# A change to a kernel

A Trainium2 kernel in raw Bass. Each change is traced through the code before it is run; then its result is given, and at the end why.

## The inputs

From the reference program:

~~~python
kernel_name = 'mk_perceiver_d1_seqx_r2_71a59c'
~~~

The reference program's inputs, by name, type and shape:

~~~text
x: float32 [16, 64, 1024]
ctx_2048: float32 [16, 1601, 1024]
L0_xattn_conv_w: float32 [64, 64]
L0_xattn_conv_b: float32 [64]
L0_xattn_bn_gamma: float32 [64]
L0_xattn_bn_beta: float32 [64]
L0_attn_Wq: float32 [1024, 1024]
L0_attn_Wk: float32 [1024, 1024]
L0_attn_Wv: float32 [1024, 1024]
L0_attn_Wo: float32 [1024, 1024]
L0_attn_lambda_q1: float32 [64]
L0_attn_lambda_k1: float32 [64]
L0_attn_lambda_q2: float32 [64]
L0_attn_lambda_k2: float32 [64]
L0_attn_g: float32 [128]
L0_ffn_W1: float32 [4096, 1024]
L0_ffn_b1: float32 [4096]
L0_ffn_W2: float32 [1024, 4096]
L0_ffn_b2: float32 [1024]
~~~

## The kernel

This version passes the check below. Parts that the changes do not touch are left out, as marked.

~~~python
from contextlib import ExitStack
import math
import numpy as np
import concourse.bass as bass
from concourse import mybir
F32 = mybir.dt.float32
F16 = mybir.dt.float16
ALU = mybir.AluOpType
ACT = mybir.ActivationFunctionType
AX = mybir.AxisListType
RED = bass.bass_isa.ReduceOp
P = 128
B, C, N = 16, 64, 1024
M = 1601
NT = B * C // P
NC = N // P
BANK = 512
MT = (M + P - 1) // P
TAIL = M - (MT - 1) * P
TM = 7
TW = TM * P
AW = P + 2
SLOTS = 8
N_GROUPS = ((7, 8), (9, 10), (11, 12), (0, 1, 2, 3), (4, 5, 6))
PV_GROUPS = N_GROUPS
LAST_GROUPS = ((0, 1, 2, 3), (6, 7, 8), (9, 10), (4, 5), (11, 12))
G = len(N_GROUPS)
UNITS = ((7, 8, 9), (10, 11, 0), (12,), (1, 2, 3), (4, 5, 6))
LAST_UNITS = ((0, 1, 2), (3, 6, 7), (8, 9, 10), (4, 5, 11), (12,))
U = len(UNITS)
SINGLES = [(mt, half) for mt in range(TM, MT) for half in range(2)]
PAIRS = SINGLES[:2] + [("wide", c) for c in range(NC)] + SINGLES[-2:]
E = len(PAIRS)
assert len(SINGLES) == E
H = 8
D = 64
HID = 4096
HC = HID // P
LO0 = 26
WT = HID * N // P // 1024
WH = WT // H
SCANS_V = 48
EPS = 1e-5
LAMBDA_INIT = 0.8 - 0.6 * math.exp(-0.3 * 12)
X_SCALE = 1024.0
H_RANGE = 32000.0
ROUND = 1.5 * 2.0 ** 23
QMAX = 7.0
Q_ACT = (2, 4, 6, 7)
H_ORDER = [(hc, j) for j in range(2) for hc in range(4)] + [(hc, j) for hc in range(4, HC) for j in range(2)]
# ... lines 51 to 53 left out
def t2_at(hc):
    last = H_ORDER.index((hc, 1))
    first = H_ORDER.index((hc - 1, 1)) + 1 if hc else 0
    return [T2_AFTER[u] for u in H_ORDER[first:last + 1] if u in T2_AFTER]
C_ID, C_PAIR, C_MASK, C_W = 0, P, 2 * P, 2 * P + D
def constants():
    c = np.zeros((P, C_W), np.float32)
    i = np.arange(P)
    c[:, C_ID:C_ID + P] = np.eye(P)
    c[:, C_PAIR:C_PAIR + P] = 0.5 * (i[:, None] % C == i[None, :] % C)
    c[:, C_MASK:C_MASK + D] = np.where(np.arange(D)[None, :] <= i[:, None] % C, 0.0, -1e30)
    return c
def build(nc, x, ctx, ctxT_in, small_w, wqk, wv, wo, lambdas, w1t, w2t, b2, consts, out):
    with ExitStack() as stack:
        sem = lambda name: stack.enter_context(nc.semaphore(name))
        BASE = nc.sbuf_base + (-nc.sbuf_base) % 32
        def sb(name, shape, at, dt=F32):
            return nc.alloc_sbuf_tensor_at(name, shape, dt, offset=BASE + at)
        KB = 1024
        ctx_sb = sb("ctx_sb", [P, MT, 2, N], 0)
        ctxT = sb("ctxT", [P, SLOTS, 2, TW], 104 * KB)
        stg = sb("stg", [P, 2, 2, BANK], 160 * KB)
        x_t = sb("x_t", [P, N], 168 * KB)
        x1s = sb("x1s", [P, 2, N], 172 * KB)
        x1T = sb("x1T", [P, 2, NC, P], 180 * KB)
        prob = sb("prob", [P, M], 188 * KB)
        attnT = sb("attnT", [P, MT, P], 188 * KB + 6432)
        lam_sb = sb("lam_sb", [P, 4 * D + 8], 205600)
        bn = sb("bn", [P, NT, 2, 6], 206656)
        conv_s = sb("conv_s", [P, AW], 207040)
        xo = sb("xo", [P, NT, N], 0)
# ... lines 85 to 117 left out
        def small(name, shape):
            n = 4 * int(np.prod(shape[1:]))
            t = sb(name, shape, at[0])
            at[0] += n + (-n) % 32
            return t
# ... lines 123 to 149 left out
        ident = cst[:, C_ID:C_ID + P]
        ps = stack.enter_context(nc.psum_tensor("ps", [P, 8 * BANK], F32))
        bank = lambda k, n=BANK: ps[:, k * BANK:k * BANK + n]
        n_dram = nc.dram_tensor("n_dram", [NT, P, N], F32).ap()
        t1_dram = nc.dram_tensor("t1_dram", [N, HID], F16).ap()
        t2_dram = nc.dram_tensor("t2_dram", [HID, N], F16).ap()
# ... lines 156 to 165 left out
        def pick(t, i):
            return t[:, bass.ds(i, 1), :].rearrange("p a n -> p (a n)")
# ... lines 168 to 171 left out
        ctxT_used = sem("ctxT_used")
# ... lines 173 to 175 left out
        act_tr, dve_tr = sem("act_tr"), sem("dve_tr")
        act_tr_out, dve_tr_out = sem("act_tr_out"), sem("dve_tr_out")
        e_done = sem("e_done")
        nmax_ready, exp_done, aug_ready = sem("nmax_ready"), sem("exp_done"), sem("aug_ready")
        at_ready, at_out = sem("at_ready"), sem("at_out")
        pv_done, pv_half, cv_free = sem("pv_done"), sem("pv_half"), sem("cv_free")
        n_in = sem("n_in")
        bn_st, bn_part, bn_avg, bn_ready = sem("bn_st"), sem("bn_part"), sem("bn_avg"), sem("bn_ready")
# ... lines 184 to 211 left out
        def apart(eng):
            eng.sem_inc(passed, 1)
        class Own:
            def __init__(self, eng, s, start=0):
                self.eng, self.s, self.start, self.n = eng, s, start, 0
            def done(self, ins):
                ins.then_inc(self.s, 1)
                self.n += 1
                self.eng.wait_ge(self.s, self.start + self.n)
        def pairs(p):
            return SINGLES if p == 0 else PAIRS
        def pair_no(p, e):
            return 1 + (E + 1) * p + e
        def width(mt):
            return P if mt < MT - 1 else TAIL
        def unit_slots(units):
            order = [mt for u in units for mt in u]
            return {mt: s for s, mt in enumerate(order)}
        def unit_bank(u):
            return (6, 7, 2, 3, 6)[u]
        block = stack.enter_context(nc.Block())
        @block.sync
        def _(sp):
            sp.dma_start(x_t[:, :], x_v[0]).then_inc(x_in, 16)
            sp.dma_start(cst[:, :], consts).then_inc(cst_in, 16)
            def load_T(q, chunks):
                for c in chunks:
                    k = NC * q + c
                    if k >= SLOTS:
                        sp.wait_ge(ctxT_used, k - SLOTS + 1)
                    sp.dma_start(ctxT[:, k % SLOTS, :, :], ctxT_in[q, c]).then_inc(ctxT_got[k % SLOTS], 16)
            def load_N(q, g):
                m0, m1 = N_GROUPS[g][0], N_GROUPS[g][-1] + 1
                full = min(m1, MT - 1)
                sp.dma_start(ctx_sb[:, m0:full, :, :], ctx[q, m0 * P:full * P].rearrange("(t p) b n -> p t b n", p=P))\
                  .then_inc(ctx_in[g], 16)
                if m1 == MT:
                    sp.dma_start(ctx_sb[0:TAIL, MT - 1, :, :], ctx[q, full * P:M]).then_inc(ctx_in[g], 16)
            load_T(0, range(NC))
            for g in range(3):
                load_N(0, g)
            sp.dma_start(sw[:, :], small_w).then_inc(small_in, 16)
            sp.dma_start(lam_sb[:, 0:4 * D], lambdas.partition_broadcast(P)).then_inc(lam_in, 16)
            load_T(1, range(0, 4))
            load_N(0, 3)
            load_N(0, 4)
            load_T(1, range(4, NC))
            for p in range(NT - 1):
                if p + 2 < NT:
                    load_T(p + 2, range(0, 4))
                for g in range(G):
                    sp.wait_ge(pv_done, G * p + g + 1)
                    load_N(p + 1, g)
                if p + 2 < NT:
                    load_T(p + 2, range(4, NC))
            sp.wait_ge(ctxT_used, NC * NT)
            sp.wait_ge(n_stored, 16 * (NT - 1))
            sp.dma_start(tok[:, 0:NT - 1, :], n_dram[0:NT - 1].rearrange("t p n -> p t n")).then_inc(n_in, 16)
            sp.wait_ge(pv_done, G * NT - 4)
            for i in range(2):
                h4 = slice(4 * i, 4 * i + 4)
                sp.dma_start(xo[:, h4, :], x_v[h4].rearrange("t p n -> p t n")).then_inc(s_in[i], 16)
            sp.wait_ge(pv_done, G * NT - 2)
            sp.dma_start(wv_sb[:, :, :], wv.rearrange("(c p) n -> p c n", p=P)).then_inc(wv_in, 16)
            sp.wait_ge(pv_done, G * NT)
            def scan_load(n, buf):
                sp.dma_start(buf[:, n % 4, :], w_tile(n)).then_inc(scan_in[n % 4], 16)
            for n in range(4):
                scan_load(n, w_scan)
            for n in range(4, SCANS_V):
# ... lines 282 to 286 left out
                if n == 24:
                    sp.wait_ge(cv_free, 2 * NT)
                    for i in range(2):
                        sp.dma_start(w_buf[i][:, :], w_tile(i)).then_inc(w_in[i], 16)
            sp.wait_ge(xs_ready, NT)
            sp.dma_start(wo_sb[:, :, :], wo.rearrange("(c p) n -> p c n", p=P)).then_inc(wo_in, 16)
            def t1_turn(n):
                sp.wait_ge(t_ready, n + 1)
                sp.dma_start(t_v[0][:, n, :], t_out[:, n % 2, :]).then_inc(t_stored[n % 2], 16)
                if n + 2 < WT:
                    sp.wait_ge(t_counted, n + 1)
                    sp.dma_start(w_buf[n % 2][:, :], w_tile(n + 2)).then_inc(w_in[n % 2], 16)
# ... lines 299 to 321 left out
            def t2_turn(n):
                sp.wait_ge(t2_ready, n + 1)
                sp.dma_start(t_v[1][:, n, :], t2_out[:, n % 2, :]).then_inc(t2_stored[n % 2], 16)
                if n + 2 < WT:
                    sp.wait_ge(t2_counted, n + 1)
                    sp.dma_start(w2_buf[:, n % 2, :], w_tile(WT + n + 2)).then_inc(w2_in[n % 2], 16)
# ... lines 328 to 340 left out
            for n in range(8, 2 * HC):
                q, hc = n // HC, n % HC
                if q and 4 <= hc < 8:
                    sp.wait_ge(y_done, 8)
                else:
# ... lines 346 to 367 left out
        def _(act):
            A = act.activation
            def sqrt(n, view=slice(0, NT)):
                act.wait_ge(var_ready, n)
                A(rs[:, 1, view], rs[:, 0, view], ACT.Sqrt).then_inc(root_ready, 1)
            def load_x(q):
                act.wait_ge(x1s_ready, q)
                act.dma_start(x_t[:, :], x_v[q]).then_inc(x_in, 16)
            def put_x1T(q):
                n = pair_no(q - 1, E)
                act.wait_ge(act_tr, n + 1)
                A(flat(x1T[:, q % 2, 0:4, :]), bank(6), ACT.Copy).then_inc(act_tr_out, 1)
            sqrt(1, slice(0, 1))
            put_x1T(0)
            load_x(1)
            for p in range(NT):
                if p:
                    act.wait_ge(cv_free, 2 * p)
                    act.dma_start(n_dram[p - 1], x1s[:, (p - 1) % 2, :]).then_inc(n_stored, 16)
                for e, pair in enumerate(pairs(p)):
                    n = BANK if pair[0] == "wide" else 4 * width(pair[0])
                    if E * p + e >= 2:
                        act.wait_ge(e_done, E * p + e - 1)
                    act.wait_ge(act_tr, pair_no(p, e) + 1)
                    A(stg[:, e % 2, 0, 0:n], bank(6, n), ACT.Copy).then_inc(act_tr_out, 1)
                    if e == 2 and p + 1 < NT:
                        sqrt(p + 2, slice(0, 1))
                    if e == 8 and p + 2 < NT:
                        load_x(p + 2)
                if p + 1 < NT:
                    put_x1T(p + 1)
                ea = 4 * (p % 2)
                act.wait_ge(nmax_ready, p + 1)
                A(prob[:, 0:2 * BANK], ps[:, ea * BANK:(ea + 2) * BANK], ACT.Exp, bias=nmx[:, 0:1], accum_out=zs[:, 0:1])\
# ... lines 402 to 408 left out
            def relu(t):
                src = tok[:, t, :] if t < NT - 1 else x1s[:, 1, :]
                A(tok[:, t, :], src, ACT.Relu, bias=bnm[:, 7:8], scale=bnm[:, 6:7]).then_inc(relu_done, 1)
            def put_v(t, hf):
                act.wait_ge(v_done, 2 * t + hf + 1)
                A(v_all[:, t, hf * BANK:hf * BANK + BANK], bank(2 * (t % 2) + hf), ACT.Copy).then_inc(v_out, 1)
            relu(NT - 1)
            act.wait_ge(n_in, 16)
            relu(0)
            relu(1)
            for t in range(NT):
# ... lines 420 to 425 left out
                for j in range(2):
                    act.wait_ge(x2_tr, 2 * t + j + 1)
                    A(x2T[:, 4 * j:4 * j + 4, P * t:P * t + P], bank(4 + 2 * (t % 2) + j).rearrange("p (c n) -> p c n", n=P),
                      ACT.Copy).then_inc(x2_out, 1)
                if t >= 1:
                    put_v(t - 1, 1)
            put_v(NT - 1, 0)
            put_v(NT - 1, 1)
            def count(n):
                act.wait_ge(t_ready, n + 1)
                A(w_buf[n % 2][:, :], t_out[:, n % 2, :], ACT.Square, accum_out=wacc[:, 1, n:n + 1]).then_inc(t_counted, 1)
            def exps(h):
                act.wait_ge(sh_ready, h)
                A(flat4(sm[:, :, :, :]), flat4(sm[:, :, :, :]), ACT.Exp, scale=float(D) ** -0.5).then_inc(p_ready, 1)
            def put_aT(h):
                for j in range(2):
                    act.wait_ge(at_done, 2 * h + j - 1)
                    A(flat(aT[:, 4 * j:4 * j + 4, :]), bank(6 + j), ACT.Copy).then_inc(a_out, 1)
            def squares(h):
                act.wait_ge(o_done, h)
                if h > 1:
                    act.wait_ge(ot_done, 2 * h - 2)
                A(flat(o_sq[:, :, :]), ps[:, 4 * BANK:6 * BANK], ACT.Square).then_inc(sq_done, 1)
                act.wait_ge(var_ready, 2 * NT + 1 + h)
                A(rs[:, 1, :], rs[:, 0, :], ACT.Sqrt).then_inc(root_ready, 1)
            def put_oT(h):
                for j in range(2):
                    act.wait_ge(ot_done, 2 * h + j - 1)
                    A(oT[:, h - 1, j * BANK:j * BANK + BANK], bank(6 + j), ACT.Copy, scale=cols[:, 3:4]).then_inc(oT_out, 1)
            for h in range(H):
                if h:
                    exps(h)
                count(WH * h)
                for j in range(2):
                    act.wait_ge(q_done, 2 * h + j + 1)
                    A(qT[:, j * BANK:j * BANK + BANK], bank(j), ACT.Copy).then_inc(q_out, 1)
                if h:
                    put_aT(h)
# ... lines 464 to 466 left out
                act.wait_ge(k_done, 2 * h + 1)
                A(kT[:, 0:BANK], bank(2), ACT.Copy).then_inc(k_out, 1)
                count(WH * h + 2)
                act.wait_ge(k_done, 2 * h + 2)
                A(kT[:, BANK:2 * BANK], bank(3), ACT.Copy).then_inc(k_out, 1)
                if h:
                    put_oT(h)
# ... lines 474 to 478 left out
            for t in range(NT):
                act.wait_ge(var_ready, 2 * NT + H + 2 + t)
                A(rs[:, 1, 0:1], rs[:, 0, 0:1], ACT.Sqrt).then_inc(root_ready, 1)
                for j in range(2):
                    act.wait_ge(x3_tr, 2 * t + j + 1)
                    A(x3h[:, 4 * j:4 * j + 4, P * t:P * t + P], bank(4 + 2 * (t % 2) + j).rearrange("p (c n) -> p c n", n=P),
                      ACT.Copy).then_inc(x3_hi, 1)
            act.wait_ge(al_ready, 1)
            for m, (hc, j) in enumerate(H_ORDER):
# ... lines 488 to 493 left out
                act.wait_ge(g_ready, m + 1)
                A(h_hi[:, hc, j * BANK:j * BANK + BANK], g, ACT.Copy, scale=al[:, 3:4]).then_inc(h_high, 1)
                if m >= 1 and H_ORDER[m - 1] in T2_AFTER:
                    n = T2_AFTER[H_ORDER[m - 1]]
                    act.wait_ge(t2_ready, n + 1)
# ... lines 499 to 501 left out
            def rounded(t):
                A(y[:, t, :], y[:, t, :], ACT.Copy, scale=ym[:, 20:21], bias=ROUND).then_inc(z_ready, 1)
            def whole(t):
                act.wait_ge(z_ready, t)
                A(y[:, t, :], y[:, t, :], ACT.Copy, bias=-ROUND).then_inc(whole_ready, 1)
            for t in range(NT):
                if t > 0:
                    rounded(t)
                if t in Q_ACT:
                    whole(t)
        @block.tensor
        def _(pe):
            mm = pe.matmul
            def put_x1T(q):
                n = pair_no(q - 1, E)
                pe.wait_ge(x1s_ready, q + 1)
                for j, (s_out, s) in enumerate(((act_tr_out, act_tr), (dve_tr_out, dve_tr))):
                    if q:
                        pe.wait_ge(s_out, n)
                    for i in range(4):
                        c = 4 * j + i
                        ins = pe.transpose(bank(6 + j)[:, i * P:i * P + P], x1s[:, q % 2, c * P:c * P + P], ident)
                    ins.then_inc(s, 1)
            def chunk_energies(q, chunks):
                ea = 4 * (q % 2)
                for c in chunks:
                    k = NC * q + c
                    pe.wait_ge(ctxT_got[k % SLOTS], 16 * (k // SLOTS) + 16)
                    if c == 0:
                        n = pair_no(q - 1, E)
                        pe.wait_ge(act_tr_out, n + 1)
                        pe.wait_ge(dve_tr_out, n + 1)
                        if q >= 2:
                            pe.wait_ge(cv_free, 2 * (q - 1))
                    for g, (m0, m1) in enumerate(((0, BANK), (BANK, TW))):
                        for b in range(2):
                            ins = mm(bank(ea + g, m1 - m0)[C * b:C * b + C, :], x1T[:, q % 2, c, C * b:C * b + C],
                                     ctxT[:, k % SLOTS, b, m0:m1], start=(c == 0), stop=(c == NC - 1))
                    ins.then_inc(ctxT_used, 1)
            def pair_transposes(p, e):
                kind, a = pairs(p)[e]
                n = pair_no(p, e)
                if e == 0:
                    pe.wait_ge(ctx_in[0], 16 * p + 16)
                    if p:
                        pe.wait_ge(at_out, U * p)
                if e in (2, 4):
                    pe.wait_ge(ctx_in[1], 16 * p + 16)
                    pe.wait_ge(ctx_in[2], 32 * p + 32)
                for b, (s_out, s) in enumerate(((act_tr_out, act_tr), (dve_tr_out, dve_tr))):
                    pe.wait_ge(s_out, n)
                    for i in range(4):
                        if kind == "wide":
                            ins = pe.transpose(bank(6 + b)[:, i * P:i * P + P], ctx_sb[:, 8 + i, b, a * P:a * P + P], ident)
                        else:
                            w, c = width(kind), 4 * a + i
                            ins = pe.transpose(bank(6 + b)[:, i * w:i * w + w], ctx_sb[0:w, kind, b, c * P:c * P + P],
                                               ident[0:w, 0:w])
                    ins.then_inc(s, 1)
            def pair_energies(p, e):
                kind, a = pairs(p)[e]
                n = pair_no(p, e)
                pe.wait_ge(act_tr_out, n + 1)
                pe.wait_ge(dve_tr_out, n + 1)
                for i in range(1 if kind == "wide" else 4):
                    c = a if kind == "wide" else 4 * a + i
                    w = BANK if kind == "wide" else width(kind)
                    if kind == "wide":
                        out = bank(2)
                    elif kind == TM:
                        out = bank(4 * (p % 2) + 1)[:, TW - BANK:BANK]
                    else:
                        m0 = (kind - 8) * P
                        out = ps[:, 2 * BANK + m0:2 * BANK + m0 + w]
                    for b in range(2):
                        ins = mm(out[C * b:C * b + C, :], x1T[:, p % 2, c, C * b:C * b + C], stg[:, e % 2, b, i * w:i * w + w],
                                 start=(c == 0), stop=(c == NC - 1))
                ins.then_inc(e_done, 1)
            def pairs_of(p):
                for e in range(1, E):
                    pair_transposes(p, e)
                    if e < E - 1:
                        pair_energies(p, e - 1)
                pair_energies(p, E - 2)
                if p + 1 < NT:
                    put_x1T(p + 1)
                pair_energies(p, E - 1)
            def weights_T(p):
                units = UNITS if p < NT - 1 else LAST_UNITS
                pe.wait_ge(exp_done, 2 * p + 2)
                pe.wait_ge(aug_ready, p + 1)
                if p + 1 < NT:
                    n = pair_no(p, E)
                    pe.wait_ge(act_tr_out, n + 1)
                    pe.wait_ge(dve_tr_out, n + 1)
                for u, mts in enumerate(units):
                    if u == U - 1:
                        pe.wait_ge(at_out, U * p + 1)
                    for i, mt in enumerate(mts):
                        w = width(mt)
                        ins = mm(bank(unit_bank(u))[0:w, i * AW:i * AW + AW], prob[:, mt * P:mt * P + w], conv_s[:, :],
                                 start=True, stop=True)
                    ins.then_inc(at_ready, 1)
            def weigh_ctx(p):
                ea = 4 * (p % 2)
                units, groups = (UNITS, PV_GROUPS) if p < NT - 1 else (LAST_UNITS, LAST_GROUPS)
                slots = unit_slots(units)
                order = [mt for g in groups for mt in g]
                for n, group in enumerate(groups):
                    parts = [(mt, hf) for hf in range(2) for mt in group] if n == G - 1 else \
                            [(mt, hf) for mt in group for hf in range(2)]
                    for mt, hf in parts:
                        w = width(mt)
                        pe.wait_ge(at_out, U * p + 1 + next(u for u, mts in enumerate(units) if mt in mts))
                        g = next(k for k, mts in enumerate(N_GROUPS) if mt in mts)
                        pe.wait_ge(ctx_in[g], (32 if g == 2 else 16) * (p + 1))
                        for b in range(2):
                            ins = mm(bank(ea + hf)[C * b:C * b + C, :], attnT[0:w, slots[mt], C * b:C * b + C],
                                     ctx_sb[0:w, mt, b, hf * BANK:hf * BANK + BANK], start=(mt == order[0]), stop=(mt == order[-1]))
                        if mt == order[-1] and hf == 0:
                            ins.then_inc(pv_half, 1)
                    ins.then_inc(pv_done, 1)
            pe.wait_ge(cst_in, 16)
            put_x1T(0)
            chunk_energies(0, range(NC))
            pair_transposes(0, 0)
            pairs_of(0)
            for p in range(NT):
                if p + 1 < NT:
                    chunk_energies(p + 1, range(0, 4))
                weights_T(p)
                weigh_ctx(p)
                if p + 1 < NT:
                    chunk_energies(p + 1, range(4, NC - 1))
                    pair_transposes(p + 1, 0)
                    chunk_energies(p + 1, range(NC - 1, NC))
                    pairs_of(p + 1)
            pe.wait_ge(bn_part, 1)
            mm(bank(0, 2), cst[:, C_PAIR:C_PAIR + P], bnm[:, 0:2], start=True, stop=True).then_inc(bn_avg, 1)
            def put_x2T(t):
                pe.wait_ge(xs_ready, t + 1)
                for j in range(2):
                    if t >= 2:
                        pe.wait_ge(x2_out, 2 * (t - 2) + j + 1)
                    for i in range(4):
                        c = 4 * j + i
                        ins = pe.transpose(bank(4 + 2 * (t % 2) + j)[:, i * P:i * P + P], x2s[:, t % 2, c * P:c * P + P], ident)
                    ins.then_inc(x2_tr, 1)
            def value(t, hf):
                if t >= 2:
                    pe.wait_ge(v_out, 2 * (t - 2) + hf + 1)
                for c in range(NC):
                    if hf == 0 and c % 4 == 0:
                        pe.wait_ge(x2_out, 2 * t + c // 4 + 1)
                    ins = mm(bank(2 * (t % 2) + hf), x2T[:, c, t * P:t * P + P], wv_sb[:, c, hf * BANK:hf * BANK + BANK],
                             start=(c == 0), stop=(c == NC - 1))
                ins.then_inc(v_done, 1)
# ... lines 659 to 665 left out
            def proj_T(w, b0, hf, done, chunks=range(NC)):
                for c in chunks:
                    ins = mm(bank(b0 + hf), wqk_sb[:, w, c, :], x2T[:, c, hf * BANK:hf * BANK + BANK],
                             start=(c == 0), stop=(c == NC - 1))
                if c == NC - 1:
                    ins.then_inc(done, 1)
            def turn(h):
                pe.wait_ge(a_ready, 2 * h)
                if h > 1:
                    pe.wait_ge(oT_out, 2 * h - 2)
                for j in range(2):
                    for i in range(4):
                        ins = pe.transpose(bank(6 + j)[:, i * P:i * P + P], a_bd[:, 4 * j + i, :], ident)
                    ins.then_inc(at_done, 1)
            def weigh(h):
                pe.wait_ge(s_read, h)
                for j in range(2):
                    pe.wait_ge(a_out, 2 * h + j - 1)
                    for i in range(4):
                        t = 4 * j + i
                        ins = mm(bank(4 + j)[:, i * P:i * P + P], aT[:, t, :], v_all[:, t, (h - 1) * P:h * P],
                                 start=True, stop=True)
                ins.then_inc(o_done, 1)
            def put_oT(h):
                pe.wait_ge(on_ready, h)
                for j in range(2):
                    for i in range(4):
                        ins = pe.transpose(bank(6 + j)[:, i * P:i * P + P], o_n[:, 4 * j + i, :], ident)
                    ins.then_inc(ot_done, 1)
            def scores(h):
                pe.wait_ge(q_out, 2 * h + 2)
                pe.wait_ge(k_out, 2 * h + 2)
                for t in range(NT):
                    for b in range(2):
                        for u in range(2):
                            tk = slice(t * P + C * b, t * P + C * b + C)
                            ins = mm(bank(4 + u)[C * b:C * b + C, t * D:t * D + D], qT[D * u:D * u + D, tk],
                                     kT[D * u:D * u + D, tk], start=True, stop=True)
                ins.then_inc(s_done, 1)
# ... lines 705 to 729 left out
            def project(t, heads, halves=range(2)):
                for hf in halves:
                    if t >= 2:
                        pe.wait_ge(x3_done, 2 * (t - 2) + hf + 1)
                    for c in heads:
                        ins = mm(bank(2 * (t % 2) + hf), oT[:, c, t * P:t * P + P], wo_sb[:, c, hf * BANK:hf * BANK + BANK],
                                 start=(c == 0), stop=(c == H - 1))
                    if c == H - 1:
                        ins.then_inc(pr_done, 1)
            def put_x3T(t):
                pe.wait_ge(xs_ready, NT + t + 1)
                for j in range(2):
                    if t >= 2:
                        pe.wait_ge(x3_lo, 2 * (t - 2) + j + 1)
                    for i in range(4):
                        c = 4 * j + i
                        ins = pe.transpose(bank(4 + 2 * (t % 2) + j)[:, i * P:i * P + P], x3s[t % 2][:, c * P:c * P + P], ident)
                    ins.then_inc(x3_tr, 1)
# ... lines 748 to 808 left out
        def _(dve):
            V = dve
            def inverse_root(own, v, root, inv, tmp):
                own.done(V.reciprocal(inv, root))
                own.done(V.tensor_tensor(tmp, inv, inv, ALU.mult))
                own.done(V.tensor_tensor(tmp, tmp, v, ALU.mult))
                own.done(V.tensor_scalar(tmp, tmp, -0.5, 1.5, ALU.mult, ALU.add))
                own.done(V.tensor_tensor(inv, inv, tmp, ALU.mult))
            own = Own(V, vec)
            def stats(q):
                V.wait_ge(x_in, 16 * q + 16)
                for j in range(2):
                    V.bn_stats(st[:, j, :], x_t[:, j * BANK:j * BANK + BANK]).then_inc(vec, 1)
                    own.n += 1
                V.wait_ge(vec, own.start + own.n)
                own.done(V.bn_aggr(mv[:, q, :], st[:, 0:2, :]))
                V.tensor_scalar(rs[:, 0, 0:1], mv[:, q, 1:2], EPS, None, ALU.add).then_inc(var_ready, 1)
            def make_x1(q):
                V.wait_ge(root_ready, q + 1)
                inverse_root(own, rs[:, 0, 0:1], rs[:, 1, 0:1], rr[:, 0, q:q + 1], t8[:, 0:1])
                if q >= 2:
                    V.wait_ge(n_stored, 16 * (q - 1))
                V.tensor_scalar(x1s[:, q % 2, :], x_t[:, :], mv[:, q, 0:1], rr[:, 0, q:q + 1], ALU.subtract, ALU.mult)\
                    .then_inc(x1s_ready, 1)
            def put_x1T(q):
                n = pair_no(q - 1, E)
                V.wait_ge(dve_tr, n + 1)
                V.tensor_copy(flat(x1T[:, q % 2, 4:8, :]), bank(7)).then_inc(dve_tr_out, 1)
            def residual(p):
                for hf, (s, n) in enumerate(((pv_half, p + 1), (pv_done, G * p + G))):
                    V.wait_ge(s, n)
                    tt = x1s[:, p % 2, hf * BANK:hf * BANK + BANK]
                    V.scalar_tensor_tensor(tt, bank(4 * (p % 2) + hf), cols[:, 0:1], tt, ALU.add, ALU.subtract)\
                        .then_inc(cv_free, 1)
                    V.wait_ge(cv_free, 2 * p + hf + 1)
                    V.bn_stats(bn[:, p, hf, :], tt).then_inc(bn_st, 1)
            stats(0)
            make_x1(0)
            put_x1T(0)
            for p in range(NT):
                ea = 4 * (p % 2)
                if p:
                    residual(p - 1)
                for e, pair in enumerate(pairs(p)):
                    n = BANK if pair[0] == "wide" else 4 * width(pair[0])
                    if E * p + e >= 2:
                        V.wait_ge(e_done, E * p + e - 1)
                    V.wait_ge(dve_tr, pair_no(p, e) + 1)
                    V.tensor_copy(stg[:, e % 2, 1, 0:n], bank(7, n)).then_inc(dve_tr_out, 1)
                    if e == 0 and p + 1 < NT:
                        stats(p + 1)
                    if e == 4:
                        V.wait_ge(e_done, E * p + 2)
                        own.done(V.tensor_reduce(mx4[:, 0:1], ps[:, ea * BANK:(ea + 2) * BANK], AX.X, ALU.max))
                    if e == 6 and p + 1 < NT:
                        make_x1(p + 1)
                V.wait_ge(e_done, E * p + E - 2)
                own.done(V.tensor_reduce(mx4[:, 1:2], bank(2), AX.X, ALU.max))
                if p + 1 < NT:
                    put_x1T(p + 1)
                V.wait_ge(e_done, E * p + E)
                own.done(V.tensor_reduce(mx4[:, 2:3], bank(3, TAIL), AX.X, ALU.max))
                V.tensor_reduce(nmx[:, :], mx4[:, 0:3], AX.X, ALU.max, negate=True).then_inc(nmax_ready, 1)
                if p == 0:
# ... lines 873 to 879 left out
                if p == 2:
                    V.wait_ge(lam_exp, 1)
                    L = 4 * D
# ... lines 883 to 888 left out
                V.tensor_scalar(conv_s[:, :], conv_bd, zs[:, 2:3], None, ALU.mult).then_inc(aug_ready, 1)
                units = UNITS if p < NT - 1 else LAST_UNITS
                slots = unit_slots(units)
                for u, mts in enumerate(units):
# ... lines 893 to 899 left out
                    V.tensor_tensor(attnT[0:n, s:s + nt, :].rearrange("p t (b c) -> p t b c", c=C),
                                    t[:, :, 0:P].rearrange("p t (b c) -> p t b c", c=C),
                                    c.unsqueeze(3).broadcast_to([n, nt, 2, C]), ALU.mult).then_inc(at_out, 1)
            residual(NT - 1)
            def scan(n, buf):
                V.wait_ge(scan_in[n % 4], 16 * (n // 4 + 1))
                V.tensor_reduce(wmx[:, n // WT, n % WT:n % WT + 1], buf[:, n % 4, :], AX.X, ALU.max,
                                apply_absolute_value=True).then_inc(scanned, 1)
            def row_stats(t):
                for j in range(2):
                    V.bn_stats(st[:, j, :], xo[:, t, j * BANK:j * BANK + BANK]).then_inc(vec, 1)
                    own.n += 1
                V.wait_ge(vec, own.start + own.n)
                own.done(V.bn_aggr(mv2[:, :], st[:, 0:2, :]))
                V.tensor_scalar(rs[:, 0, 0:1], mv2[:, 1:2], EPS, None, ALU.add).then_inc(var_ready, 1)
            def both(t):
                if t % 4 == 0:
                    V.wait_ge(s_in[t // 4], 16)
                own.done(V.tensor_scalar(xo[:, t, :], xo[:, t, :], rr[:, 1, t:t + 1], rr[:, 2, t:t + 1], ALU.mult, ALU.add))
            def norm2(t):
                V.wait_ge(relu_done, t + 2 if t < NT - 1 else 1)
                own.done(V.tensor_tensor(xo[:, t, :], xo[:, t, :], tok[:, t, :], ALU.add))
                row_stats(t)
                V.wait_ge(root_ready, NT + 2 + t)
                inverse_root(own, rs[:, 0, 0:1], rs[:, 1, 0:1], rs[:, 2, 0:1], t8[:, 0:1])
                if t >= 2:
                    V.wait_ge(x2_tr, 2 * t - 2)
                V.tensor_scalar(x2s[:, t % 2, :], xo[:, t, :], mv2[:, 0:1], rs[:, 2, 0:1], ALU.subtract, ALU.mult)\
                    .then_inc(xs_ready, 1)
# ... lines 929 to 961 left out
            def threshold(m):
                V.wait_ge(wmax_all, m + 1)
                own.done(V.tensor_scalar(thr[:, 0, m:m + 1], wpk[:, 2 + m:3 + m], 0.05, None, ALU.mult))
                own.done(V.tensor_scalar(thr[:, 1, m:m + 1], thr[:, 0, m:m + 1], -1.0, None, ALU.mult))
            threshold(0)
            def ternary(n):
                V.wait_ge(w_in[n % 2], 16 * (n // 2 + 1))
                if n >= 2:
                    V.wait_ge(t_stored[n % 2], 16 * (n // 2))
                    V.wait_ge(t_counted, n - 1)
                t, w = t_out[:, n % 2, :], w_buf[n % 2]
                own.done(V.tensor_scalar(t, w[:, :], thr[:, 1, 0:1], None, ALU.is_lt))
                own.done(V.scalar_tensor_tensor(t, w[:, :], thr[:, 0, 0:1], t, ALU.is_gt, ALU.subtract))
                V.scalar_tensor_tensor(w[:, :], w[:, :], 1.0, t, ALU.mult, ALU.mult, accum_out=wacc[:, 0, n:n + 1])\
                    .then_inc(t_ready, 1)
            def ternary2(n):
                V.wait_ge(w2_in[n % 2], 16 * (n // 2 + 1))
                if n >= 2:
                    V.wait_ge(t2_stored[n % 2], 16 * (n // 2))
                    V.wait_ge(t2_counted, n - 1)
                t, w = t2_out[:, n % 2, :], w2_buf[:, n % 2, :]
                own.done(V.tensor_scalar(t, w, thr[:, 1, 1:2], None, ALU.is_lt))
                own.done(V.scalar_tensor_tensor(t, w, thr[:, 0, 1:2], t, ALU.is_gt, ALU.subtract))
                V.scalar_tensor_tensor(w, w, 1.0, t, ALU.mult, ALU.mult, accum_out=wacc[:, 0, n:n + 1]).then_inc(t2_ready, 1)
            def totals(m, ready, counted):
                V.wait_ge(ready, WT)
                V.wait_ge(counted, WT)
                V.tensor_reduce(wsum[:, m, :], wacc[:, :, :], AX.X, ALU.add).then_inc(tot_ready, 1)
            def alpha(m):
                V.wait_ge(tot_sum, m + 1)
                own.done(V.tensor_scalar(alph[:, 2 * m:2 * m + 1], wtot[:, m, 1:2], 1.0, None, ALU.max))
                own.done(V.reciprocal(alph[:, 2 * m:2 * m + 1], alph[:, 2 * m:2 * m + 1]))
                own.done(V.tensor_tensor(alph[:, 2 * m + 1:2 * m + 2], wtot[:, m, 0:1], alph[:, 2 * m:2 * m + 1], ALU.mult))
            s3 = sm[:, :, :, :].rearrange("p u t s -> p (u t) s")
            wide = lambda a: a.unsqueeze(2).broadcast_to([P, 2 * NT, D])
            def shift(h):
                V.wait_ge(s_done, h)
                mask = cst[:, C_MASK:C_MASK + D].unsqueeze(1).broadcast_to([P, 2 * NT, D])
                V.tensor_tensor(s3, ps[:, 4 * BANK:6 * BANK].rearrange("p (a s) -> p a s", s=D), mask, ALU.add).then_inc(s_read, 1)
                V.wait_ge(s_read, h)
                own.done(V.tensor_reduce(sx[:, 0, :], s3, AX.X, ALU.max))
                V.tensor_tensor(s3, s3, wide(sx[:, 0, :]), ALU.subtract).then_inc(sh_ready, 1)
            def combine(h):
                V.wait_ge(p_ready, h)
                own.done(V.tensor_reduce(sx[:, 1, :], s3, AX.X, ALU.add))
                own.done(V.reciprocal(sx[:, 2, :], sx[:, 1, :]))
                own.done(V.tensor_scalar(sx[:, 2, NT:2 * NT], sx[:, 2, NT:2 * NT], neg_lam[:, 0:1], None, ALU.mult))
                own.done(V.tensor_tensor(s3, s3, wide(sx[:, 2, :]), ALU.mult))
                if h > 1:
                    V.wait_ge(at_done, 2 * h - 2)
                for b in range(2):
                    r = slice(C * b, C * b + C)
                    V.tensor_tensor(a_bd[r, :, C * b:C * b + C], sm[r, 0], sm[r, 1], ALU.add).then_inc(a_ready, 1)
            def normal(h):
                V.wait_ge(sq_done, h)
                own.done(V.tensor_reduce(t8[:, :], o_sq[:, :, :], AX.X, ALU.add))
                V.tensor_scalar(rs[:, 0, :], t8[:, :], 1.0 / P, EPS, ALU.mult, ALU.add).then_inc(var_ready, 1)
                V.wait_ge(root_ready, 2 * NT + 1 + h)
                inverse_root(own, rs[:, 0, :], rs[:, 1, :], rs[:, 2, :], t8[:, :])
                V.tensor_tensor(o_n[:, :, :], ps[:, 4 * BANK:6 * BANK].rearrange("p (t n) -> p t n", n=P),
                                rs[:, 2, :].unsqueeze(2).broadcast_to([P, NT, P]), ALU.mult).then_inc(on_ready, 1)
# ... lines 1023 to 1047 left out
            def low_part(t):
                for j in range(2):
                    V.wait_ge(x3_hi, 2 * t + j + 1)
                    c = slice(4 * j, 4 * j + 4)
                    V.tensor_tensor(x3l[:, c, P * t:P * t + P], bank(4 + 2 * (t % 2) + j).rearrange("p (c n) -> p c n", n=P),
                                    x3h[:, c, P * t:P * t + P], ALU.subtract).then_inc(x3_lo, 1)
# ... lines 1054 to 1120 left out
_INS = ("x", "ctx", "ctxT", "small", "wqk", "wv", "wo", "lambdas", "w1t", "w2t", "b2",
        "consts")
def kernel(x, ctx_2048, L0_xattn_conv_w, L0_xattn_conv_b, L0_xattn_bn_gamma, L0_xattn_bn_beta, L0_attn_Wq, L0_attn_Wk,
# ... lines 1124 to 1150 left out
    aps = [nc.dram_tensor(f"in_{n}", arrays[f"in_{n}"].shape, mybir.dt.from_np(arrays[f"in_{n}"].dtype),
                          kind="ExternalInput").ap() for n in _INS]
    out = nc.dram_tensor("out", (B * C, N), F32, kind="ExternalOutput").ap()
# ... lines 1154 to 1157 left out
~~~

## The check

Each version is built for the chip and then run in the instruction-level simulator with its race detector on. The run must end, and the outputs must be finite and agree with the reference within bounds. A version can fail by a data race, a semaphore race, a deadlock, NaN or inf, wrong values, a read of memory that it has not written, or a refusal by the build. The simulator fills memory that was never written with NaN and refuses most reads of bytes that still belong to an earlier tile.

## Change 1, to the kernel above

~~~diff
--- before.py
+++ after.py
@@ -17,19 +17,19 @@
 BANK = 512
 MT = (M + P - 1) // P
 TAIL = M - (MT - 1) * P
-TM = 7
+TM = 8
 TW = TM * P
 AW = P + 2
-SLOTS = 8
-N_GROUPS = ((7, 8), (9, 10), (11, 12), (0, 1, 2, 3), (4, 5, 6))
+SLOTS = 6
+N_GROUPS = ((8, 9), (10,), (11, 12), (0, 1, 2, 3), (4, 5, 6, 7))
 PV_GROUPS = N_GROUPS
 LAST_GROUPS = ((0, 1, 2, 3), (6, 7, 8), (9, 10), (4, 5), (11, 12))
 G = len(N_GROUPS)
-UNITS = ((7, 8, 9), (10, 11, 0), (12,), (1, 2, 3), (4, 5, 6))
+UNITS = ((8, 9, 10), (11, 0, 1), (12,), (2, 3, 4), (5, 6, 7))
 LAST_UNITS = ((0, 1, 2), (3, 6, 7), (8, 9, 10), (4, 5, 11), (12,))
 U = len(UNITS)
 SINGLES = [(mt, half) for mt in range(TM, MT) for half in range(2)]
-PAIRS = SINGLES[:2] + [("wide", c) for c in range(NC)] + SINGLES[-2:]
+PAIRS = [("wide", c) for c in range(NC)] + SINGLES[-2:]
 E = len(PAIRS)
 assert len(SINGLES) == E
 H = 8
@@ -72,7 +72,7 @@
         KB = 1024
         ctx_sb = sb("ctx_sb", [P, MT, 2, N], 0)
         ctxT = sb("ctxT", [P, SLOTS, 2, TW], 104 * KB)
-        stg = sb("stg", [P, 2, 2, BANK], 160 * KB)
+        stg = sb("stg", [P, 4, 2, BANK], 152 * KB)
         x_t = sb("x_t", [P, N], 168 * KB)
         x1s = sb("x1s", [P, 2, N], 172 * KB)
         x1T = sb("x1T", [P, 2, NC, P], 180 * KB)
@@ -222,6 +222,8 @@
             return SINGLES if p == 0 else PAIRS
         def pair_no(p, e):
             return 1 + (E + 1) * p + e
+        def pair_bank(p, e, b):
+            return 6 + b if e % 2 == 0 else 4 - 4 * (p % 2) + b
         def width(mt):
             return P if mt < MT - 1 else TAIL
         def unit_slots(units):
@@ -247,23 +249,31 @@
                   .then_inc(ctx_in[g], 16)
                 if m1 == MT:
                     sp.dma_start(ctx_sb[0:TAIL, MT - 1, :, :], ctx[q, full * P:M]).then_inc(ctx_in[g], 16)
-            load_T(0, range(NC))
-            for g in range(3):
-                load_N(0, g)
+            load_N(0, 0)
+            load_T(0, range(0, 4))
+            load_N(0, 1)
+            load_T(0, range(4, 6))
+            load_N(0, 2)
             sp.dma_start(sw[:, :], small_w).then_inc(small_in, 16)
             sp.dma_start(lam_sb[:, 0:4 * D], lambdas.partition_broadcast(P)).then_inc(lam_in, 16)
+            load_T(0, range(6, NC))
             load_T(1, range(0, 4))
             load_N(0, 3)
+            load_T(1, range(4, 6))
             load_N(0, 4)
-            load_T(1, range(4, NC))
             for p in range(NT - 1):
+                load_T(p + 1, range(6, NC))
                 if p + 2 < NT:
-                    load_T(p + 2, range(0, 4))
-                for g in range(G):
+                    load_T(p + 2, range(0, 2))
+                for g in range(4):
                     sp.wait_ge(pv_done, G * p + g + 1)
                     load_N(p + 1, g)
                 if p + 2 < NT:
-                    load_T(p + 2, range(4, NC))
+                    load_T(p + 2, range(2, 4))
+                sp.wait_ge(pv_done, G * p + G)
+                load_N(p + 1, 4)
+                if p + 2 < NT:
+                    load_T(p + 2, range(4, 6))
             sp.wait_ge(ctxT_used, NC * NT)
             sp.wait_ge(n_stored, 16 * (NT - 1))
             sp.dma_start(tok[:, 0:NT - 1, :], n_dram[0:NT - 1].rearrange("t p n -> p t n")).then_inc(n_in, 16)
@@ -386,10 +396,10 @@
                     act.dma_start(n_dram[p - 1], x1s[:, (p - 1) % 2, :]).then_inc(n_stored, 16)
                 for e, pair in enumerate(pairs(p)):
                     n = BANK if pair[0] == "wide" else 4 * width(pair[0])
-                    if E * p + e >= 2:
-                        act.wait_ge(e_done, E * p + e - 1)
+                    if E * p + e >= 4:
+                        act.wait_ge(e_done, E * p + e - 3)
                     act.wait_ge(act_tr, pair_no(p, e) + 1)
-                    A(stg[:, e % 2, 0, 0:n], bank(6, n), ACT.Copy).then_inc(act_tr_out, 1)
+                    A(stg[:, e % 4, 0, 0:n], bank(pair_bank(p, e, 0), n), ACT.Copy).then_inc(act_tr_out, 1)
                     if e == 2 and p + 1 < NT:
                         sqrt(p + 2, slice(0, 1))
                     if e == 8 and p + 2 < NT:
@@ -543,19 +553,22 @@
                 n = pair_no(p, e)
                 if e == 0:
                     pe.wait_ge(ctx_in[0], 16 * p + 16)
-                    if p:
-                        pe.wait_ge(at_out, U * p)
-                if e in (2, 4):
+                if e == (4 if p == 0 else 0):
                     pe.wait_ge(ctx_in[1], 16 * p + 16)
+                if e == (6 if p == 0 else 0):
                     pe.wait_ge(ctx_in[2], 32 * p + 32)
+                if e == 0 and p:
+                    pe.wait_ge(at_out, U * p)
+                if e == 1 and p:
+                    pe.wait_ge(cv_free, 2 * p)
                 for b, (s_out, s) in enumerate(((act_tr_out, act_tr), (dve_tr_out, dve_tr))):
-                    pe.wait_ge(s_out, n)
+                    pe.wait_ge(s_out, n - 1)
                     for i in range(4):
                         if kind == "wide":
-                            ins = pe.transpose(bank(6 + b)[:, i * P:i * P + P], ctx_sb[:, 8 + i, b, a * P:a * P + P], ident)
+                            ins = pe.transpose(bank(pair_bank(p, e, b))[:, i * P:i * P + P], ctx_sb[:, 8 + i, b, a * P:a * P + P], ident)
                         else:
                             w, c = width(kind), 4 * a + i
-                            ins = pe.transpose(bank(6 + b)[:, i * w:i * w + w], ctx_sb[0:w, kind, b, c * P:c * P + P],
+                            ins = pe.transpose(bank(pair_bank(p, e, b))[:, i * w:i * w + w], ctx_sb[0:w, kind, b, c * P:c * P + P],
                                                ident[0:w, 0:w])
                     ins.then_inc(s, 1)
             def pair_energies(p, e):
@@ -568,24 +581,23 @@
                     w = BANK if kind == "wide" else width(kind)
                     if kind == "wide":
                         out = bank(2)
-                    elif kind == TM:
-                        out = bank(4 * (p % 2) + 1)[:, TW - BANK:BANK]
                     else:
                         m0 = (kind - 8) * P
                         out = ps[:, 2 * BANK + m0:2 * BANK + m0 + w]
                     for b in range(2):
-                        ins = mm(out[C * b:C * b + C, :], x1T[:, p % 2, c, C * b:C * b + C], stg[:, e % 2, b, i * w:i * w + w],
+                        ins = mm(out[C * b:C * b + C, :], x1T[:, p % 2, c, C * b:C * b + C], stg[:, e % 4, b, i * w:i * w + w],
                                  start=(c == 0), stop=(c == NC - 1))
                 ins.then_inc(e_done, 1)
-            def pairs_of(p):
-                for e in range(1, E):
-                    pair_transposes(p, e)
-                    if e < E - 1:
-                        pair_energies(p, e - 1)
-                pair_energies(p, E - 2)
+            def two(what, p, e):
+                what(p, e)
+                what(p, e + 1)
+            def later_pairs(p):
+                for e in range(4, E, 2):
+                    two(pair_transposes, p, e)
+                    two(pair_energies, p, e - 2)
                 if p + 1 < NT:
                     put_x1T(p + 1)
-                pair_energies(p, E - 1)
+                two(pair_energies, p, E - 2)
             def weights_T(p):
                 units = UNITS if p < NT - 1 else LAST_UNITS
                 pe.wait_ge(exp_done, 2 * p + 2)
@@ -623,9 +635,21 @@
                     ins.then_inc(pv_done, 1)
             pe.wait_ge(cst_in, 16)
             put_x1T(0)
-            chunk_energies(0, range(NC))
-            pair_transposes(0, 0)
-            pairs_of(0)
+            two(pair_transposes, 0, 0)
+            chunk_energies(0, range(0, 2))
+            two(pair_transposes, 0, 2)
+            two(pair_energies, 0, 0)
+            chunk_energies(0, range(2, 4))
+            two(pair_energies, 0, 2)
+            two(pair_transposes, 0, 4)
+            chunk_energies(0, range(4, 6))
+            two(pair_transposes, 0, 6)
+            two(pair_energies, 0, 4)
+            chunk_energies(0, range(6, NC))
+            two(pair_transposes, 0, 8)
+            two(pair_energies, 0, 6)
+            put_x1T(1)
+            two(pair_energies, 0, 8)
             for p in range(NT):
                 if p + 1 < NT:
                     chunk_energies(p + 1, range(0, 4))
@@ -633,9 +657,11 @@
                 weigh_ctx(p)
                 if p + 1 < NT:
                     chunk_energies(p + 1, range(4, NC - 1))
-                    pair_transposes(p + 1, 0)
+                    two(pair_transposes, p + 1, 0)
                     chunk_energies(p + 1, range(NC - 1, NC))
-                    pairs_of(p + 1)
+                    two(pair_transposes, p + 1, 2)
+                    two(pair_energies, p + 1, 0)
+                    later_pairs(p + 1)
             pe.wait_ge(bn_part, 1)
             mm(bank(0, 2), cst[:, C_PAIR:C_PAIR + P], bnm[:, 0:2], start=True, stop=True).then_inc(bn_avg, 1)
             def put_x2T(t):
@@ -849,18 +875,18 @@
                 ea = 4 * (p % 2)
                 if p:
                     residual(p - 1)
+                if p + 1 < NT:
+                    stats(p + 1)
                 for e, pair in enumerate(pairs(p)):
                     n = BANK if pair[0] == "wide" else 4 * width(pair[0])
-                    if E * p + e >= 2:
-                        V.wait_ge(e_done, E * p + e - 1)
+                    if E * p + e >= 4:
+                        V.wait_ge(e_done, E * p + e - 3)
                     V.wait_ge(dve_tr, pair_no(p, e) + 1)
-                    V.tensor_copy(stg[:, e % 2, 1, 0:n], bank(7, n)).then_inc(dve_tr_out, 1)
-                    if e == 0 and p + 1 < NT:
-                        stats(p + 1)
-                    if e == 4:
-                        V.wait_ge(e_done, E * p + 2)
+                    V.tensor_copy(stg[:, e % 4, 1, 0:n], bank(pair_bank(p, e, 1), n)).then_inc(dve_tr_out, 1)
+                    if e == 7:
+                        V.wait_ge(ctxT_used, NC * (p + 1))
                         own.done(V.tensor_reduce(mx4[:, 0:1], ps[:, ea * BANK:(ea + 2) * BANK], AX.X, ALU.max))
-                    if e == 6 and p + 1 < NT:
+                    if e == 5 and p + 1 < NT:
                         make_x1(p + 1)
                 V.wait_ge(e_done, E * p + E - 2)
                 own.done(V.tensor_reduce(mx4[:, 1:2], bank(2), AX.X, ALU.max))
~~~

### Trace

1. The diff, in order.
- Constants: `TM` 8, so `TW` 1024. `SLOTS` 6. New `N_GROUPS` and `UNITS`. `PAIRS` is 8 wide plus 2 singles.
- `stg` goes from 2 to 4 slots, at 152 KB.
- New `pair_bank(p, e, b)`: even pairs use banks 6 and 7, odd pairs use the bank pair that p's energies do not use.
- SP: loads of `ctxT` and `ctx_sb` reordered, gated by `ctxT_used` and `pv_done`.
- ACT: `stg` slot `e % 4`, `e_done` wait weakened by two, bank from `pair_bank`.
- PE `pair_transposes`: `ctx_in` waits moved, new `cv_free` wait at e=1, `s_out` wait changed from `n` to `n - 1`.
- PE `pair_energies`: `TM` branch removed, slot `e % 4`.
- PE order: `two`, `later_pairs`, a hand-written schedule for p=0 and a new tail per p.
- DVE: `stats` moved earlier, same copy changes, maximum at e=7, `make_x1` at e=5.

2. Space. `ctx_sb` holds 13·2·1024·4 = 106496 bytes, which is 104 KB. `ctxT` holds 6·2·1024·4 = 49152 bytes, so 104 to 152 KB. `stg` holds 4·2·512·4 = 16384 bytes, so 152 to 168 KB, and `x_t` starts at 168 KB. The three meet without overlap, provided no left-out buffer relies on the old layout.

3. Counts. `SINGLES` covers mt 8 to 12 in two halves, 10 entries, and `PAIRS` is 8 + 2 = 10, so the assert holds. Energies: chunks give mt 0 to 7 in two 512-wide halves, wide pairs read `8 + i` for mt 8 to 11 into bank 2, and mt 12 goes to bank 3 at `m0` = 512. The removed branch served mt 7, which the chunks now cover. The units list each of 0 to 12 once, and so do the groups; only group 2 contains the last tile, matching its doubled count of 32.

4. First trips on the tensor queue. The new start is `put_x1T(0)` followed directly by `two(pair_transposes, 0, 0)`. `put_x1T(0)` writes `bank(6 + j)` for j = 0 and 1, and increments `act_tr` and `dve_tr` to 1. ACT then reads it: `A(flat(x1T[:, q % 2, 0:4, :]), bank(6), ACT.Copy).then_inc(act_tr_out, 1)`, and DVE reads `bank(7)` in the same way. Each copy takes its output semaphore from 0 to 1.

5. Which wait stands before pair (0, 0) writes banks 6 and 7 again? `pair_no(0, 0)` = 1 + 11·0 + 0 = 1, so `pe.wait_ge(s_out, n - 1)` is a wait for 0, met at once. `pair_bank(0, 0, b)` is `6 + b`, the banks just filled. Before the change the same place waited for `n` = 1, and `chunk_energies(0, ...)`, which waits for `n + 1` = 1 at c == 0, also stood ahead.

6. Could another wait carry the order? For e = 0 and p = 0 there is `pe.wait_ge(ctx_in[0], 16)`, which counts only the load of mt 8 and 9. SP issues that load with no wait on ACT or DVE. `at_out` and `cv_free` are skipped since p is 0. Earlier PE waits are `cst_in` and `x1s_ready`, both before the copies exist. `act_tr_out` is first required at 1 or more by pair (0, 1), whose `n - 1` is 1, after pair (0, 0) has been issued. Nothing orders ACT's read of bank 6, or DVE's read of bank 7, with the new transposes.

7. Consequence. TensorE writes a bank that ScalarE (or VectorE) reads, in the same quadrants. The Trainium skill's PSUM page says that two engines on one bank and quadrant collide and that the hardware does not arbitrate, so a semaphore must guard it. The copy could also put ctx data into `x1T`. The unordered pair exists on every schedule, even if the load happens to arrive late.

8. Does the same gap open for p ≥ 1? `n - 1` = 11p, while the `x1T` copy for p raises the count to 11p + 1. But `chunk_energies(p, range(0, 4))` at c == 0 waits for `pair_no(p - 1, E) + 1` = 11p + 1 on both semaphores, ahead of pair (p, 0) in the tensor queue. Closed there; only p = 0 lost it.

9. Later pairs with `n - 1`. Pair (0, 2): n = 3, waits for 2, which covers the `x1T` copy and pair 0, the last user of bank 6. Pair (0, 3) waits for 3, covering pair 1, the last user of banks 4 and 5. Pair (p, 9) waits for 11p + 9, covering pair 7. `put_x1T(p + 1)` waits for 11(p + 1), covering every pair of p.

10. Odd banks against the weighted sums. At p = 1 odd pairs use banks 0 and 1, which held p = 0's output. `if e == 1 and p: pe.wait_ge(cv_free, 2 * p)` waits for 2, both residual reads. For the next chunks, q = 1 writes banks 4 and 5, and its c == 0 wait needs all of p = 0's copies. These hold.

11. `stg` slots. Within p, slot reuse at e = 4 waits for `e_done` ≥ 10p + 1, so pair 0 is consumed. Across p, 10 mod 4 is 2, so pair (1, 0) rewrites slot 0, last used by pair (0, 8), while the wait is only for 7. The copy also waits for `act_tr` of pair (1, 0), issued after pair energies (0, 9). The Trainium skill's TensorE page states that matmuls complete in program order, so pair 8's read has ended. Ordering exists through that increment.

12. Deadlock check. SP's `load_T(0, range(6, NC))` needs `ctxT_used` 1 and 2, met by chunks 0 and 1. `load_T(1, range(0, 4))` needs 3 to 6, chunks 2 to 5, whose intervening transposes need `ctx_in[1]`, already issued. `load_T(1, range(4, 6))` needs 7 and 8. In the middle, `load_T(2, range(0, 2))` needs 11 and 12, given by q = 1 chunks 0 to 3. `load_T(2, range(2, 4))` needs 13 and 14, after `weigh_ctx(0)`, whose data is already loaded. DVE's e = 7 wait for `NC * (p + 1)` is 8 at p = 0, met before pair 8's transposes. No cycle appears.

13. `make_x1` at e = 5 follows ACT's square root at e = 2 and precedes `load_x` at e = 8, which waits for `x1s_ready`; moving `stats` before the loop leaves its `x_in` wait in place.

14. Weighing. The only fault found is at the very start: pair (0, 0) overwrites banks 6 and 7 while the `x1T` copies may still read them. It is unordered on every schedule and met before any output could be compared, so a race report is expected ahead of wrong values.

Verdict before the run: it fails with a data race (chance of passing: 4 in 100).

### Result

The version failed with a data race.

~~~text
PsumBankConflict: PSUM bank conflict (core 0): PE WRITE(ps) and the earlier Activation READ(ps) both use PSUM bank 6, partitions 0-31, and nothing orders them: the earlier instruction is Activation instruction #2 and engine PE is only synchronized with Activation instructions through #1.
Prior Instruction I-976 : ACT Activation wait:S[act_tr]>=1 out=[dt.float32@x1T_54_set:[[2048, 128], [1, 512]]] in=[dt.float32@ps_set+3072:[[4096, 128], [1, 512]], 0, 1, 0] func=ActivationFunctionType.Copy  update:S[act_tr_out]++1
Current Instruction I-2095 :  PE Matmult wait:S[act_tr_out]>=0 out=[dt.float32@ps_set+3072:[[4096, 128], [1, 128]]] in=[dt.float32@cst_95_set:[[320, 128], [1, 128]], dt.float32@ctx_sb_49_set+16384:[[26624, 128], [1, 128]]] start_tensor_calc=True stop_tensor_calc=True is_transpose=True tile_size=(128, 128) tile_position=(0, 0) 
~~~

## Trying a fix

Steps 4 to 6 found this: Activation instruction #2, I-976, is the `x1T` copy from bank 6; PE's I-2095 is pair (0, 0), whose `S[act_tr_out]>=0` is `n - 1`. A repair can require count 1 on both output semaphores; `e == 0` restores `n`.

~~~diff
--- before.py
+++ after.py
@@ -563,5 +563,5 @@
                     pe.wait_ge(cv_free, 2 * p)
                 for b, (s_out, s) in enumerate(((act_tr_out, act_tr), (dve_tr_out, dve_tr))):
-                    pe.wait_ge(s_out, n - 1)
+                    pe.wait_ge(s_out, n if e == 0 else n - 1)
                     for i in range(4):
                         if kind == "wide":
~~~

Pair (0, 0) now waits for both `x1T` copies, which need only `put_x1T(0)`, already issued, so no cycle arises. For later p the value 11p + 1 is already required by the first chunk. Pairs with e of 1 or more keep their overlap across two bank pairs. The remaining risk is a second fault hidden behind the first, such as a left-out buffer that relied on the old layout of `ctxT` and `stg`; the printed waits and counts agree. Chance of passing: 84 in 100.

The patched version passed the check.

The pass confirms that requiring count 1 before pair (0, 0) removes the reported conflict; the patched version was not run on a chip. The patch cures the fault on both semaphores. It gives up only the overlap of that first pair with the two `x1T` copies. For later p the wait is already met, so no order is added. That left-out buffers suit the new layout is borne out only as far as this check sees.

## Why change 1 failed

The rule, from the skill's PSUM page: two engines that use one bank and quadrant must be ordered by a semaphore. Before the change two waits protected these lines: `pair_transposes` waited for `n`, and `chunk_energies(0, range(NC))` stood ahead of it with its own wait at `c == 0`.

A chip would be exposed too: the PSUM page says such overlap is not arbitrated, raises an error and corrupts reads. How often the timing overlaps is not run.

The trace in hindsight. The forecast before the first run was right: a data race, at the start of the tensor queue. Steps 5 and 6 decided it and hold. The pass fits steps 8 to 13, since the patched version keeps the bank choice, the `stg` slots, the load order and `n - 1` for e above 0. It does not settle step 2's proviso about left-out buffers beyond this check.

To carry over. When bank alternation lets a wait drop from `n` to `n - 1`, work out the first trip and find which instruction last used that bank: a different kind of user just before the loop, here `put_x1T(0)`, breaks the two-step distance. Check also which wait a reordered block used to supply.
